# A change to a kernel

A Trainium2 kernel in raw Bass. Each change is traced through the code before it is run; then its result is given, and at the end why.

## The inputs

From the reference program:

~~~python
kernel_name = 'mk_decoder_preln_d1_seqx_r4_f8b758'
~~~

The reference program's inputs, by name, type and shape:

~~~text
x: float32 [16, 128, 256]
ctx_512: float32 [16, 128, 128]
L0_attn_w_qkv: float32 [3072, 256]
L0_attn_w_proj: float32 [256, 1024]
L0_attn_b_proj: float32 [256]
L0_xattn_Wq: float32 [256, 1024]
L0_xattn_Wk: float32 [128, 1024]
L0_xattn_Wv: float32 [128, 1024]
L0_xattn_Wo: float32 [1024, 256]
L0_xattn_bo: float32 [256]
L0_ffn_wi_w: float32 [1024, 256]
L0_ffn_wo_w: float32 [256, 1024]
L0_ffn_lora_As: float32 [8, 16, 256]
L0_ffn_lora_Bs: float32 [8, 1024, 16]
L0_ffn_top_k_indices: int32 [2]
L0_ffn_top_k_values: float32 [2]
~~~

## The kernel

This version passes the check below. Parts that the changes do not touch are left out, as marked.

~~~python
import numpy as np
import concourse.bass as bass
from concourse import mybir
from concourse.alu_op_type import AluOpType as ALU
F32 = mybir.dt.float32
F32R = mybir.dt.float32r
BF16 = mybir.dt.bfloat16
I16 = mybir.dt.int16
I32 = mybir.dt.int32
ACT = mybir.ActivationFunctionType
AX = mybir.AxisListType.X
P = 128
B, NT, D = 16, 128, 256
H, DH = 16, 64
E = H * DH
F = 1024
CTX = 128
RANK = 16
GB = 4
G = B // GB
TOK = GB * NT
KD = D // P
NP = H // 2
NF = F // P
NQ = 4
STEP = 256
QW = E // NQ
FIX = 4096.0
GROW = 1.0 + 2.0 ** -22
LOW = -(8.0 * FIX - 1.0)
EPS = 1e-5
# ... lines 32 to 42 left out
LAG = 3
def build(nc, x, ctxT, wqk, wv, wp, b_proj, wB, bo, wiT, wdT, lora_A, lora_AT, lora_BT, top_i, top_v, out):
    place, mem = sbuf_map(nc)
    def sb(name, shape, dtype, at=None):
        return place(name, shape, dtype, at)[0]
    x_sb = sb("x_sb", [P, B, D], F32)
    region_a = mem["at"]
    wqk_hi = sb("wqk_hi", [P, NP, KD, 2, P], F32R)
    wqk_lo, wqk_at, _ = place("wqk_lo", [P, NP, KD, 2, P], F32R)
    wv_hi = sb("wv_hi", [P, NQ, KD, QW], F32R)
    wv_lo, wv_at, _ = place("wv_lo", [P, NQ, KD, QW], F32R)
    region_p = mem["at"]
    wp_hi = sb("wp_hi", [P, NP, D], F32R)
    wp_lo, wp_at, _ = place("wp_lo", [P, NP, D], F32R)
# ... lines 57 to 59 left out
    wqk_raw = sb("wqk_raw", [P, NP, KD, 2, P], F32, at=wqk_at)
    wv_raw = sb("wv_raw", [P, NQ, KD, QW], F32, at=wv_at)
    wp_raw = sb("wp_raw", [P, NP, D], F32, at=wp_at)
    wB_raw = sb("wB_raw", [P, 6, E], F32, at=wB_at)
    raw_b = sb("raw_b", [P, E], F32)
    xn = sb("xn", [P, GB, D], F32)
    xnT_hi = sb("xnT_hi", [P, KD, TOK], F32R)
    xnT_lo = sb("xnT_lo", [P, KD, TOK], F32R)
# ... lines 68 to 73 left out
    la0_raw, _, nxt = place("la0_raw", [96, D], F32, at=p_at)
    la0, _, nxt = place("la0", [96, D], F32R, at=nxt)
# ... lines 76 to 86 left out
    ident = sb("ident", [P, P], F32)
    ident_b = sb("ident_b", [P, P], BF16)
    bias_a = sb("bias_a", [P, D], F32)
    bn_st = sb("bn_st", [P, GB, 6], F32)
    mv = sb("mv", [P, GB, 2], F32)
    veps = sb("veps", [P, GB], F32)
    rstd = sb("rstd", [P, GB], F32)
    mhalf = sb("mhalf", [P, GB], F32)
    sums = sb("sums", [P, 8], F32)
    rsum = sb("rsum", [P, 2, 8], F32)
    rsc = sb("rsc", [P, 2, 8], F32)
# ... lines 98 to 104 stand in the diff
    cw_lo, cw_at, nxt = place("cw_lo", [P, 4, F], F32R, at=nxt)
    p_f, _, nxt = place("p_f", [P, 2, 8, NT], F32, at=nxt)
    cT_raw, _, nxt = place("cT_raw", [P, TOK], F32, at=nxt)
    cT_hi, _, nxt = place("cT_hi", [P, TOK], F32R, at=nxt)
    cT_lo, _, nxt = place("cT_lo", [P, TOK], F32R, at=nxt)
# ... lines 110 to 113 left out
    wd_hi, wd_lo, wd_raw = (w[:, 2:4, :].rearrange("p a (f d) -> p (a f) d", d=D) for w in (cw_hi, cw_lo, cw_raw))
    lb1T, _, nxt = place("lb1T", [96, F], F32R, at=region_p)
    lb2T, _, nxt = place("lb2T", [96, F], F32R, at=nxt)
    laT_hi, _, nxt = place("laT_hi", [P, KD, P], F32R, at=nxt)
    laT_lo, _, nxt = place("laT_lo", [P, KD, P], F32R, at=nxt)
    lb_raw, _, nxt = place("lb_raw", [96, F], F32, at=nxt)
    la_raw, _, nxt = place("la_raw", [P, KD, 2 * RANK], F32, at=nxt)
# ... lines 121 to 130 left out
    banks = [nc.alloc_psum_tensor(f"bank{i}", [P, 512], F32) for i in range(8)]
    y_ps = banks[0:2]
    proj_ps = banks[2:4]
    s_ps = banks[4:6]
    t_ps = banks[6]
    o_ps = banks[7]
    one_ps = banks[2]
    pT_ps = (banks[3], banks[6])
    low_ps = banks[2]
    up_ps = banks[4:8]
    def sem(name):
        return nc.alloc_semaphore(name)
    ld_x = [None] + [sem(f"ld_x{g}") for g in range(1, G)]
    ld_x0 = [sem(f"ld_x0_{b}") for b in range(GB)]
    ld_qk = [sem(f"ld_qk{s}") for s in range(NP)]
    ld_v = [sem(f"ld_v{q}") for q in range(NQ)]
    lh_qk = [None] + [sem(f"lh_qk{s}") for s in range(1, NP)]
    lh_v = [None] + [sem(f"lh_v{q}") for q in range(1, NQ)]
    lh_wp, lh_wB, lh_wd = (sem(n) for n in ("lh_wp", "lh_wB", "lh_wd"))
    ld_wp, ld_b, ld_bb, ld_top, out_done = (sem(n) for n in ("ld_wp", "ld_b", "ld_bb", "ld_top", "out_done"))
    ld_wB, ld_ctx, ld_idx = sem("ld_wB"), sem("ld_ctx"), sem("ld_idx")
    ld_wi, ld_wd, ld_la, ld_la0, ld_lb = (sem(n) for n in ("ld_wi", "ld_wd", "ld_la", "ld_la0", "ld_lb"))
    g_warm = sem("g_warm")
    w0_hi, w0_lo, w_lo, wB_done, g_tick = sem("w0_hi"), sem("w0_lo"), sem("w_lo"), sem("wB_done"), sem("g_tick")
    b_chi, b_clo, b_blk, b_q, b_k, b_v = (
        sem(n) for n in ("b_chi", "b_clo", "b_blk", "b_q", "b_k", "b_v"))
    b_S, b_mx, b_e, b_rs, b_p, b_T = (sem(n) for n in ("b_S", "b_mx", "b_e", "b_rs", "b_p", "b_T"))
    b_pT, b_av, b_ohi, b_olo, b_pj = (sem(n) for n in ("b_pT", "b_av", "b_ohi", "b_olo", "b_pj"))
    b_z, b_xb, b_x = sem("b_z"), sem("b_xb"), sem("b_x")
    g_la, g_la0, g_lb, cw_done = sem("g_la"), sem("g_la0"), sem("g_lb"), sem("cw_done")
    m_mm, m_out, m_sum, m_hi = (sem(n) for n in ("m_mm", "m_out", "m_sum", "m_hi"))
# ... lines 162 to 171 stand in the diff
    a_av, a_osgn, a_oi, a_ohi, a_olo, a_pj = (sem(n) for n in ("a_av", "a_osgn", "a_oi", "a_ohi", "a_olo", "a_pj"))
    a_z, a_zn, a_zi, a_zf, a_x = (sem(n) for n in ("a_z", "a_zn", "a_zi", "a_zf", "a_x"))
    g_bias = sem("g_bias")
    def wait(eng, s, value):
        if isinstance(value, int) and value <= 0:
            return
        eng.wait_ge(s, value)
    LOW_ORDER = (("qk", 1), ("qk", 2), ("v", 1), ("qk", 3), ("qk", 4), ("v", 2), ("p", 0), ("qk", 5), ("p", 1),
                 ("qk", 6), ("v", 3), ("p", 2), ("qk", 7), ("p", 3))
    def low_count(kind, i):
        return LOW_ORDER.index((kind, i)) + 1
    def low_part(kind, i):
# ... lines 184 to 187 left out
        return (w[:, i, :, :, :].rearrange("p k a c -> p (k a c)") for w in (wqk_raw, wqk_hi, wqk_lo))
    wq_hi, wq_lo = ([w[:, i, :] for i in range(KD)] for w in (wB_hi, wB_lo))
    wk_hi, wk_lo = wB_hi[:, 2, :], wB_lo[:, 2, :]
    wvB_hi, wvB_lo = wB_hi[:, 3, :], wB_lo[:, 3, :]
    wo_hi, wo_lo = (w[:, 4:6, :].rearrange("p a (t d) -> p (a t) d", d=D) for w in (wB_hi, wB_lo))
    with nc.Block() as block:
        @block.sync
        def _(sp):
            def load_x(g):
                sp.dma_start(x_sb[:, g * GB:(g + 1) * GB, :],
                             x[g * GB:(g + 1) * GB].rearrange("b p d -> p b d")).then_inc(ld_x[g], 16)
            for b in range(2):
                sp.dma_start(x_sb[:, b, :], x[b]).then_inc(ld_x0[b], 16)
            sp.dma_start(wqk_raw[:, 0, :, :, :], wqk[:, 0, :, :, :]).then_inc(ld_qk[0], 16)
            sp.wait_ge(ld_qk[0], 16)
            for kind, i in LOW_ORDER:
                if kind == "qk":
                    sp.dma_start(wqk_raw[:, i, :, :, :], wqk[:, i, :, :, :]).then_inc(ld_qk[i], 16)
                elif kind == "v":
                    sp.dma_start(wv_raw[:, i, :, :], wv[:, i, :, :]).then_inc(ld_v[i], 16)
                elif i == 0:
                    sp.dma_start(wp_raw[:, :, :], wp).then_inc(ld_wp, 16)
                if (kind, i) == ("qk", 4):
                    load_x(1)
            sp.dma_start(bias_a[:, :], b_proj.partition_broadcast(P)).then_inc(ld_b, 16)
            for g in range(2, G):
                load_x(g)
            sp.dma_start(bias_b[:, :], bo.partition_broadcast(P)).then_inc(ld_bb, 16)
            sp.dma_start(top_sb[:, :], top_v.partition_broadcast(P)).then_inc(ld_top, 16)
            sp.dma_start(wB_raw[:, :, :], wB).then_inc(ld_wB, 16)
            sp.wait_ge(a_blk, BLOCKS * (G - 1) + 18)
            sp.dma_start(cT_raw[:, :], ctxT[:, 0:TOK]).then_inc(ld_ctx, 16)
            sp.wait_ge(a_blk, BLOCKS * G)
            sp.dma_start(idx_sb[:, :], top_i.rearrange("(a k) -> a k", a=1)).then_inc(ld_idx, 16)
            for g in range(G):
                if g > 0:
                    wait(sp, b_clo, g)
                    sp.dma_start(cT_raw[:, :], ctxT[:, g * TOK:(g + 1) * TOK]).then_inc(ld_ctx, 16)
                else:
                    sp.dma_start(wi_raw[:, :, :], wiT).then_inc(ld_wi, 16)
                    sp.dma_start(wd_raw[:, :, :], wdT).then_inc(ld_wd, 16)
                    sp.wait_ge(a_pj, NP * G)
                    sp.wait_ge(ld_idx, 16)
                    for k in range(2):
                        expert = sp.value_load(idx_sb[0:1, k:k + 1], min_val=0, max_val=lora_AT.shape[0] - 1)
                        sp.dma_start(la_raw[:, :, k * RANK:(k + 1) * RANK],
                                     lora_AT[bass.ds(expert, 1), :, :, :].rearrange("a p k r -> p (a k) r")).then_inc(ld_la, 16)
                        if k == 0:
                            sp.wait_ge(g_la0, 1)
                        for j in range(3):
                            at = 32 * j + k * RANK
                            if k == 0:
                                sp.dma_start(la0_raw[at:at + RANK, :],
# ... lines 241 to 251 stand in the diff
                if kind == "v":
                    nc.gpsimd.dma_start(wv_hi[:, i, :, :], wv[:, i, :, :]).then_inc(lh_v[i], 16)
                elif kind == "qk":
                    nc.gpsimd.dma_start(wqk_hi[:, i, :, :, :], wqk[:, i, :, :, :]).then_inc(lh_qk[i], 16)
                elif i == 0:
                    nc.gpsimd.dma_start(wp_hi[:, :, :], wp).then_inc(lh_wp, 16)
            def minus_high(lo, raw, hi, width):
                for c in range(0, width, STEP):
                    last = nc.gpsimd.tensor_tensor(lo[:, c:c + STEP], raw[:, c:c + STEP], hi[:, c:c + STEP].bitcast(F32),
                                                   ALU.subtract)
                return last
            def make_low(kind, i):
                raw_in, hi_in = {"qk": (ld_qk, lh_qk), "v": (ld_v, lh_v), "p": ((ld_wp,) * 4, (lh_wp,) * 4)}[kind]
                pool.wait_ge(raw_in[i], 16)
                pool.wait_ge(hi_in[i], 16)
                raw, hi, lo = low_part(kind, i)
                minus_high(lo, raw, hi, 512).then_inc(w_lo, 1)
            nc.gpsimd.memset(s_sgn[:, 0, :], 0.0).then_inc(g_warm, 1)
# ... lines 270 to 292 stand in the diff
                nc.gpsimd.tensor_tensor(rsc[:, half, :], rsum[:, half, :], growth[:, :], ALU.mult).then_inc(a_rsc, 1)
                wait(pool, a_T, n - 1)
                wait(pool, a_rsc, n + 1)
                nc.gpsimd.sem_inc(g_tick, 1)
                for t in range(8):
                    i = nc.gpsimd.tensor_scalar(p_int[:, half, t, :], e_sb[:, half, t, :], rsc[:, half, t:t + 1], -0.5,
                                                ALU.mult, ALU.add)
# ... lines 300 to 307 left out
            def a_add_rows(g, j):
# ... lines 309 to 311 left out
                nc.gpsimd.tensor_scalar(raw_b[:, j * TOK:(j + 1) * TOK], zi[:, j, :], LOW, 1.0 / FIX, ALU.max,
                                        ALU.mult).then_inc(a_zf, 1)
                wait(pool, a_zf, count)
                nc.gpsimd.sem_inc(g_tick, 1)
                for b in range(2):
                    xx = x_sb[:, bass.ds((g - 1) * GB + 2 * j + b, 1), :].rearrange("p a d -> p (a d)")
                    i = nc.gpsimd.tensor_tensor(xx, xx, raw_b[:, j * TOK + b * D:j * TOK + (b + 1) * D], ALU.add)
                i.then_inc(a_x, 1)
# ... lines 320 to 329 stand in the diff
                    pool.wait_ge(g_bias, 1)
                if not first and s == 3:
                    a_limited(g, 0)
                if not first and s == 4:
                    a_limited(g, 1)
# ... lines 335 to 341 left out
                if not first and s in (0, 2):
                    chunk = 2 * (g - 1) + s // 2
                    raw, hi, lo = (w[:, bass.ds(chunk, 1), :].rearrange("p a e -> p (a e)") for w in (wB_raw, wB_hi, wB_lo))
                    minus_high(lo, raw, hi, E).then_inc(wB_done, 1)
            inv_std(0, scaled=True)
            for part in LOW_ORDER[0:6]:
                load_high(*part)
            pool.wait_ge(ln_xn, 1)
# ... lines 350 to 375 left out
            def b_weights(n, half):
# ... lines 377 to 379 left out
                for t in range(8):
                    i = nc.gpsimd.tensor_scalar(p_f[:, half, t, :], e_sb[:, half, t, :], rsum[:, half, t:t + 1], 0.0, ALU.mult, ALU.add)
                i.then_inc(b_p, 1)
            def b_add_bias(g, j):
                if j == 0:
                    wait(pool, ln_xn, G + g + 1)
                    if isinstance(g, int):
                        pool.wait_ge(ld_bb, 16)
                nc.gpsimd.sem_inc(g_tick, 1)
                for b in range(2):
                    xx = x_sb[:, bass.ds(g * GB + 2 * j + b, 1), :].rearrange("p a d -> p (a d)")
                    i = nc.gpsimd.tensor_tensor(xx, xx, bias_b[:, :], ALU.add)
                i.then_inc(b_xb, 1)
            def b_add_rows(g, j):
# ... lines 394 to 396 left out
                for b in range(2):
                    xx = x_sb[:, bass.ds((g - 1) * GB + 2 * j + b, 1), :].rearrange("p a d -> p (a d)")
                    i = nc.gpsimd.tensor_tensor(xx, xx, raw_b[:, j * TOK + b * D:j * TOK + (b + 1) * D], ALU.add)
# ... lines 400 to 402 left out
            def merged_sum(c):
                pool.wait_ge(m_out, c + 1)
                kt, cols = merge_chunk(c)
                w = cw_raw[:, kt, cols].rearrange("p a f -> p (a f)")
                for col in range(0, TOK, STEP):
                    i = nc.gpsimd.tensor_tensor(w[:, col:col + STEP], w[:, col:col + STEP], merge[:, col:col + STEP], ALU.add)
                i.then_inc(m_sum, 1)
            def merged_low(c):
                pool.wait_ge(m_hi, c + 1)
                kt, cols = merge_chunk(c)
                lo, raw, hi = (w[:, kt, cols].rearrange("p a f -> p (a f)") for w in (cw_lo, cw_raw, cw_hi))
# ... lines 414 to 416 left out
            def b_slot(g, s, first=False, merging=False):
# ... lines 418 to 427 left out
                if s == 2 and not first and not merging:
                    pool.wait_ge(ld_wd, 16)
                    pool.wait_ge(lh_wd, 16)
                    raw, hi, lo = (w[:, bass.ds(g, 1), :].rearrange("p a f -> p (a f)") for w in (cw_raw, cw_hi, cw_lo))
# ... lines 432 to 436 left out
                if merging:
# ... lines 438 to 449 left out
                    if s == 2:
                        nc.gpsimd.tensor_scalar(lb2T[:, :], lb1T[:, :].bitcast(F32), lora_sign[:, 0:1], 0.0, ALU.mult,
                                                ALU.add).then_inc(g_lb, 1)
# ... lines 453 to 456 left out
            for s in range(NP):
                b_slot(0, s, first=True)
                if s == 0:
                    nc.gpsimd.dma_start(wd_hi[:, :, :], wdT).then_inc(lh_wd, 16)
# ... lines 461 to 494 left out
            for j in range(2):
                xx = x_sb[:, (G - 1) * GB + 2 * j:(G - 1) * GB + 2 * j + 2, :].rearrange("p a d -> p (a d)")
                nc.gpsimd.tensor_tensor(xx, xx, raw_b[:, j * TOK:(j + 1) * TOK], ALU.add).then_inc(b_x, 1)
            for g in range(G - 1):
                inv_std(2 * G + g + 1)
        @block.tensor
        def _(pe):
            def split3(out_, w_pair, m_pair, first, last, **kw):
                (wh, wl), (mh, ml) = w_pair, m_pair
                pe.matmul(out_, wl, mh, start=first, stop=False, **kw)
                pe.matmul(out_, wh, ml, start=False, stop=False, **kw)
                return pe.matmul(out_, wh, mh, start=False, stop=last, **kw)
            pe.wait_ge(g_warm, 1)
            def keep_busy(count):
# ... lines 509 to 515 stand in the diff
                for kt in range(KD):
                    for b in range(GB):
                        last = pe.transpose(proj_ps[kt][:, b * P:(b + 1) * P], xn[:, b, kt * P:(kt + 1) * P],
                                            ident[:, :])
                    last.then_inc(ln_T, 1)
# ... lines 521 to 525 left out
            def a_block(g, m, weights):
                a_block_free(g, m)
                for kt in range(KD):
                    if m == 0 and kt == 1:
                        wait(pe, ln_lo, 2 * g + 2)
                    last = split3(proj_ps[m % 2][:, :], [w[:, kt, :] for w in weights],
                                  [t[:, kt, :] for t in (xnT_hi, xnT_lo)], kt == 0, kt == KD - 1)
                last.then_inc(a_blk, 1)
            def a_rows(g, s):
                m = 3 * s + 2
                a_block_free(g, m)
                for i in range(2):
                    b = 2 * (s % 2) + i
                    for kt in range(KD):
                        last = split3(proj_ps[m % 2][:, i * QW:(i + 1) * QW],
                                      [t[:, kt, b * P:(b + 1) * P] for t in (xnT_hi, xnT_lo)],
                                      [w[:, s // 2, kt, :] for w in (wv_hi, wv_lo)], i == 0 and kt == 0, kt == KD - 1,
# ... lines 543 to 561 left out
            def project_out(n, p, ready, done, weights, y_free, batches=range(GB)):
# ... lines 563 to 565 left out
                for b in batches:
                    first = p == 0 and b % 2 == 0
                    last = split3(y_ps[b // 2][:, (b % 2) * D:(b % 2 + 1) * D],
                                  [t[:, b * P:(b + 1) * P] for t in (oT_hi, oT_lo)],
                                  [w[:, p, :] for w in weights], first, p == NP - 1, skip_group_check=True)
                if GB - 1 in batches:
# ... lines 572 to 580 left out
                                         start=True, stop=True)
                        if b == GB - 1:
                            last.then_inc(a_S, 1)
            def a_slot(g, s, first=False):
                n = NP * g + s
# ... lines 586 to 595 stand in the diff
                        if first:
                            wait(pe, w_lo, low_count("p", p // 2))
                        project_out(n - LAG - 1, p, a_olo, a_pj, (wp_hi, wp_lo), (a_z, 2 * g), batches)
                project(range(GB) if s < NP - 1 else (0, 1, 2))
                if first and s == 0:
                    wait(pe, w0_lo, 2)
                elif first and s % 2 == 0:
                    wait(pe, w_lo, low_count("v", s // 2))
                a_rows(g, s)
                if s == NP - 1:
                    project((3,))
                if lagged:
                    p = (s - LAG) % NP
                    gg = g if s >= LAG else g - 1
# ... lines 610 to 617 stand in the diff
            for s in range(NP):
                a_slot(0, s, first=True)
            with pe.Fori(1, G) as g:
                for s in range(NP):
                    a_slot(g, s)
            pe.wait_ge(wB_done, 6)
            def b_block(g, s, what):
                if what == "q":
                    wait(pe, ln_lo, 2 * (G + g) + 2)
                    wait(pe, b_k, NP * g + s)
                    for kt in range(KD):
                        last = split3(one_ps[:, :], [w[kt][:, s * P:(s + 1) * P] for w in (wq_hi, wq_lo)],
                                      [t[:, kt, :] for t in (xnT_hi, xnT_lo)], kt == 0, kt == KD - 1)
                elif what == "k":
                    wait(pe, b_v, NP * g + s + 1)
                    last = split3(one_ps[:, :], [w[:, s * P:(s + 1) * P] for w in (wk_hi, wk_lo)],
                                  [t[:, :] for t in (cT_hi, cT_lo)], True, True)
                else:
# ... lines 636 to 638 left out
                    col = QW * (s // 2)
                    for i in range(2):
                        b = 2 * (s % 2) + i
                        last = split3(one_ps[:, i * QW:(i + 1) * QW], [t[:, b * P:(b + 1) * P] for t in (cT_hi, cT_lo)],
                                      [w[:, col:col + QW] for w in (wvB_hi, wvB_lo)], i == 0, True,
                                      skip_group_check=True)
                last.then_inc(b_blk, 1)
            def b_transpose(n, half):
                wait(pe, b_p, n + 1)
                if isinstance(n, int) and n == 0:
                    wait(pe, a_aT, NP * G)
                wait(pe, b_pT, n)
                for hh in range(2):
                    for b in range(GB):
                        last = pe.transpose(pT_ps[hh][:, b * P:(b + 1) * P], p_f[:, half, GB * hh + b, :], ident[:, :])
                last.then_inc(b_T, 1)
            def b_attend(n, p, v_count):
                wait(pe, b_pT, n + 1)
                wait(pe, b_v, v_count)
                if isinstance(n, int) and n == 0:
# ... lines 659 to 666 left out
            def b_scores(g, n, s):
                wait(pe, b_q, n + 1)
                wait(pe, b_k, n + 1)
                if isinstance(n, int) and n == 0:
# ... lines 671 to 680 left out
            def b_merge(c):
# ... lines 682 to 684 left out
                kt, half = c // 2, c % 2
                pe.matmul(pT_ps[0][:, :], la0[:, kt * P:(kt + 1) * P], lb1T[:, half * TOK:(half + 1) * TOK],
                          start=True, stop=True).then_inc(m_mm, 1)
            def b_slot(g, s, first=False, drain=False, merging=False):
                n = NP * g + s
                lagged = not (first and s < LAG) and not (drain and s >= LAG)
# ... lines 691 to 699 left out
                def project(batches=range(GB)):
                    p = (s - LAG - 1) % NP
                    if first and s <= LAG:
                        project_out(NP * G + s - LAG - 1, p, a_olo, a_pj, (wp_hi, wp_lo), None, batches)
                    else:
                        project_out(n - LAG - 1, p, b_olo, b_pj, (wo_hi, wo_lo),
                                    (a_z, 2 * G) if first else (b_z, 2 * g), batches)
# ... lines 707 to 714 left out
                if drain:
# ... lines 716 to 718 left out
                    elif s < LAG:
# ... lines 720 to 746 left out
                if s == NP - 1:
# ... lines 748 to 750 left out
                    normed_T(G + g + 1, free)
# ... lines 752 to 759 left out
            def c_low(g, first):
# ... lines 761 to 764 left out
                for kt in range(KD):
                    last = split3(low_ps[:, :], [w[:, kt, :] for w in (laT_hi, laT_lo)],
                                  [t[:, kt, :] for t in (xnT_hi, xnT_lo)], kt == 0, kt == KD - 1)
                last.then_inc(c_t, 1)
            def c_up(g, s):
                if isinstance(g, int) and g == 0:
                    pe.wait_ge(*(((b_e, NP * G),) * 2 + ((b_pT, NP * G), (b_olo, NP * G)))[s % 4])
                wait(pe, c_r1, NF * g + s - 3)
                for kt in range(KD):
                    last = split3(up_ps[s % 4][:, :], [w[:, kt, s * P:(s + 1) * P] for w in (wi_hi, wi_lo)],
                                  [t[:, kt, :] for t in (xnT_hi, xnT_lo)], kt == 0, kt == KD - 1)
# ... lines 776 to 782 left out
            for s in range(LAG):
                b_slot(G, s, drain=True)
            def c_slot(g, s, first=False, last=False, drain=False):
                n = NF * g + s
                if not drain and s > (2 if first else 0):
                    c_up(g, s)
                if s == NF - 1 and not last:
                    normed_T(2 * G + g + 1, lambda: wait(pe, c_tlo, g + 1))
                if not (first and s < 2) and not (drain and s >= 1):
                    c_low_rank(g, (s - 1) % NF, n - 1)
                if not (first and s < 3):
                    p = (s - 3) % NF
                    wait(pe, c_glo, n - 2)
                    if p == 0 and first:
                        wait(pe, b_z, 2 * G)
                    elif p == 0:
                        wait(pe, c_x, 2 * g)
                    for b in range(GB):
                        last = split3(y_ps[b // 2][:, (b % 2) * D:(b % 2 + 1) * D],
# ... lines 802 to 810 stand in the diff
                    c_up(0, 2)
                    b_slot(G, LAG, drain=True)
                elif s == 0 and not drain:
                    c_low(g, False)
                    c_up(g, 0)
            for s in range(NF):
                c_slot(0, s, first=True)
            with pe.Fori(1, G - 1) as g:
                for s in range(NF):
                    c_slot(g, s)
            for s in range(NF):
                c_slot(G - 1, s, last=True)
            for s in range(3):
                c_slot(G, s, drain=True)
        @block.scalar
        def _(act):
            for b in range(2, GB):
                nc.scalar.dma_start(x_sb[:, b, :], x[b]).then_inc(ld_x0[b], 16)
            nc.scalar.dma_start(wv_raw[:, 0, :, :], wv[:, 0, :, :]).then_inc(ld_v[0], 16)
            for kind, raw_in in (("qk", ld_qk[0]), ("v", ld_v[0])):
# ... lines 831 to 833 left out
            def xnT_high(n):
                for kt in range(KD):
                    wait(act, ln_T, 2 * n + kt + 1)
                    nc.scalar.copy(xnT_hi[:, kt, :], proj_ps[kt][:, :]).then_inc(ln_hi, 1)
            def sign_of(g, m):
                wait(act, a_blk, BLOCKS * g + m + 1)
                wait(act, a_ri, BLOCKS * g + m - 1)
                nc.scalar.activation(sgn[:, m % 2, :], proj_ps[m % 2][:, :], ACT.Sign).then_inc(a_sgn, 1)
            def a_weightsT(n):
                wait(act, a_T, n + 1)
                wait(act, a_av, n)
                nc.scalar.activation(aT_sb[:, :, :].rearrange("p a t -> p (a t)"), t_ps[:, :].bitcast(I16),
                                     ACT.Copy, scale=GROW / FIX).then_inc(a_aT, 1)
            def a_exp(n, half, i):
# ... lines 848 to 851 left out
                for j in range(4):
                    t = 4 * i + j
                    last = nc.scalar.activation(e_sb[:, half, t, :], si[:, i, j * P:(j + 1) * P], ACT.Exp,
                                                scale=1.0 / FIX, accum_out=sums[:, t:t + 1])
# ... lines 856 to 892 left out
            def b_y_out(g):
                wait(act, b_pj, NP * g)
                if isinstance(g, int) and g == G:
# ... lines 896 to 898 left out
                for j in range(2):
                    nc.scalar.copy(raw_b[:, j * TOK:(j + 1) * TOK], y_ps[j][:, :]).then_inc(b_z, 1)
            def merged_high(c):
                act.wait_ge(m_sum, c + 1)
                kt, half = c // 2, c % 2
                nc.scalar.copy(cw_hi[:, kt, half * TOK:(half + 1) * TOK],
                               cw_raw[:, kt, half * TOK:(half + 1) * TOK]).then_inc(m_hi, 1)
            def b_slot(g, s, first=False, drain=False, merging=False):
                n = NP * g + s
                lagged = not (first and s < LAG) and not (drain and s >= LAG)
                if not drain:
# ... lines 910 to 925 left out
                if (not (first and s == 0)) and not (drain and s >= 1):
# ... lines 927 to 952 left out
                if s == NP - 1 and not drain:
# ... lines 954 to 966 left out
            for s in range(LAG):
                b_slot(G, s, drain=True)
                if s == 0:
                    c_low_high(0)
            def c_slot(g, s, first=False, last=False, drain=False):
                n = NF * g + s
                if s == NF - 1 and not last:
                    xnT_high(2 * G + g + 1)
                if not (first and s < 1) and not (drain and s >= 1):
                    p = (s - 1) % NF
# ... lines 977 to 979 left out
                if s == 0 and not drain and not first:
                    c_low_high(g)
                if not (first and s < 1) and not (drain and s >= 1):
# ... lines 983 to 985 left out
                    wait(act, c_dn, n - 2)
# ... lines 987 to 989 left out
            for s in range(NF):
                c_slot(0, s, first=True)
            with act.Fori(1, G - 1) as g:
                for s in range(NF):
                    c_slot(g, s)
            for s in range(NF):
                c_slot(G - 1, s, last=True)
            c_slot(G, 0, drain=True)
        @block.vector
        def _(dve):
            V = nc.vector
            def norm_stats(n, g, batches=range(GB)):
                for b in batches:
                    i = V.bn_stats(bn_st[:, b, :], x_sb[:, bass.ds(g * GB + b, 1), :].rearrange("p a d -> p (a d)"))
                if GB - 1 in batches:
                    i.then_inc(ln_bn, 1)
# ... lines 1006 to 1011 stand in the diff
                i.then_inc(ln_mv, 1)
            def norm_apply(n, g, T_count, batches=range(GB)):
                wait(dve, T_count[0], T_count[1])
                wait(dve, g_rstd, n + 1)
# ... lines 1016 to 1022 stand in the diff
                norm_stats(0, 0, (b,))
            dve.wait_ge(ln_bn, 1)
            norm_moments()
            dve.wait_ge(w0_hi, 1)
# ... lines 1027 to 1033 stand in the diff
                    wait(dve, ln_hi, 2 * n + kt + 1)
                    V.tensor_tensor(xnT_lo[:, kt, :], proj_ps[kt][:, :], xnT_hi[:, kt, :].bitcast(F32),
                                    ALU.subtract).then_inc(ln_lo, 1)
            def to_int(g, m):
                wait(dve, a_sgn, BLOCKS * g + m + 1)
                wait(dve, a_fx, BLOCKS * g + m - 1)
                V.scalar_tensor_tensor(ri[:, m % 2, :], sgn[:, m % 2, :], -0.5, proj_ps[m % 2][:, :],
                                       ALU.mult, ALU.add).then_inc(a_ri, 1)
# ... lines 1042 to 1053 stand in the diff
            def v_rows(s):
                return v_sb[:, 2 * (s % 2):2 * (s % 2) + 2, QW * (s // 2):QW * (s // 2) + QW]
            def a_out(n):
                wait(dve, a_osgn, n + 1)
                wait(dve, a_olo, n)
                V.scalar_tensor_tensor(oi[:, :], o_sgn[:, :], -0.5, o_ps[:, :], ALU.mult, ALU.add).then_inc(a_oi, 1)
            def a_out_low(n):
                wait(dve, a_pj, n)
                wait(dve, a_ohi, n + 1)
                V.tensor_tensor(oT_lo[:, :], oi[:, :], oT_hi[:, :].bitcast(F32), ALU.subtract).then_inc(a_olo, 1)
            def a_recip(n, half):
                wait(dve, a_e, 2 * n + 2)
                wait(dve, a_rsc, n - 1)
                V.reciprocal(rsum[:, half, :], sums[:, :]).then_inc(a_rs, 1)
            def y_out(g):
                wait(dve, a_pj, NP * g)
                wait(dve, a_x, 2 * g)
                bias = bias_a[:, :].rearrange("p (a d) -> p a d", a=1).broadcast_to([P, 2, D])
                for j in range(2):
                    V.tensor_tensor(raw_b[:, j * TOK:(j + 1) * TOK].rearrange("p (a d) -> p a d", a=2),
                                    y_ps[j][:, :].rearrange("p (a d) -> p a d", a=2), bias, ALU.add).then_inc(a_z, 1)
            def round_y(g, j):
                count = 2 * (g - 1) + j + 1
                wait(dve, a_zn, count)
                V.scalar_tensor_tensor(zi[:, j, :], raw_b[:, j * TOK:(j + 1) * TOK], GROW, near[:, :], ALU.mult,
                                       ALU.subtract).then_inc(a_zi, 1)
            def between_groups(g, s, first):
# ... lines 1081 to 1083 left out
                if s in (apply_at, 6):
                    norm_apply(g + 1, (g + 1) % G, (ln_T, 2 * g + 2), (0, 1) if s == apply_at else (2, 3))
                if not first and s == LAG:
                    y_out(g)
                if not first and s in (4, 5):
                    round_y(g, s - 4)
# ... lines 1090 to 1096 stand in the diff
                    dve.wait_ge(g_bias, 1)
                    for loaded in ld_x[2:]:
                        dve.wait_ge(loaded, 16)
                between_groups(g, s, first)
                stats_done = s == (3 if first else 1)
                if stats_done:
                    wait(dve, ln_bn, g + 2)
                to_int(g, 3 * s + 2)
# ... lines 1105 to 1117 left out
                for i in range(2):
                    wait(dve, a_ssgn, 2 * n + i + 1)
                    V.scalar_tensor_tensor(si[:, i, :], s_sgn[:, i, :], -0.5, s_ps[i][:, :], ALU.mult,
                                           ALU.add).then_inc(a_si, 1)
                for i in range(2):
                    wait(dve, a_si, 2 * n + i + 1)
                    V.tensor_scalar(si[:, i, :], si[:, i, :], LOW, None, ALU.max).then_inc(a_clip, 1)
            dve.wait_ge(w0_hi, 2)
            raw, hi, lo = low_part("v", 0)
            V.tensor_tensor(lo, raw, hi.bitcast(F32), ALU.subtract).then_inc(w0_lo, 1)
# ... lines 1128 to 1133 left out
            def c_expert0(g, s, n):
                wait(dve, c_u, n + 1)
                wait(dve, c_g, n - 1)
                V.tensor_scalar(hid0[:, s % 2, :], up_ps[s % 4][:, :], 0.0, top_sb[:, 0:1], ALU.max,
                                ALU.mult).then_inc(c_g0, 1)
            def b_v_rows(g, s):
                wait(dve, b_blk, BLOCKS * g + 3 * s + 2)
                V.tensor_copy(v_rows(s), one_ps[:, :].rearrange("p (a c) -> p a c", a=2)).then_inc(b_v, 1)
            def b_k_rows(g, s):
                n = NP * g + s
                if isinstance(n, int) and n < 2:
# ... lines 1145 to 1147 left out
                V.tensor_copy(k_sb[:, s % 2, :], one_ps[:, :]).then_inc(b_k, 1)
            def b_slot(g, s, first=False, drain=False):
                n = NP * g + s
                lagged = not (first and s < LAG) and not (drain and s >= LAG)
                if not drain:
                    if s == 0 and not first:
                        wait(dve, b_chi, g + 1)
                        V.tensor_tensor(cT_lo[:, :], cT_raw[:, :], cT_hi[:, :].bitcast(F32), ALU.subtract).then_inc(b_clo, 1)
                if not drain and s in (5, 6):
                    norm_apply(G + g + 1, (g + 1) % G, (ln_T, 2 * (G + g) + 2), (0, 1) if s == 5 else (2, 3))
                if (not (first and s == 0)) and not (drain and s >= 1):
                    for hh in range(2):
                        wait(dve, b_S, 2 * n - 1 + hh)
                        half = slice(GB * hh, GB * hh + GB)
                        V.tensor_reduce(neg_max[:, half], s_ps[hh][:, :].rearrange("p (a t) -> p a t", a=GB), AX,
# ... lines 1163 to 1165 left out
                if lagged:
# ... lines 1167 to 1170 left out
                    for hh in range(2):
                        i = V.tensor_copy(aT_sb[:, GB * hh:GB * hh + GB, :].rearrange("p a t -> p (a t)"),
                                          pT_ps[hh][:, :])
                    i.then_inc(b_pT, 1)
                if drain and s == LAG - 1:
                    for up in range(2):
                        c_expert0(0, up, up)
                if not drain:
# ... lines 1179 to 1198 left out
                if (not (first and s == 0)) and not (drain and s >= 1):
# ... lines 1200 to 1203 left out
                    V.reciprocal(rsum[:, (s - 1) % 2, :], sums[:, :]).then_inc(b_rs, 1)
                if first and s < LAG:
                    a_out(NP * G + s - LAG)
                if lagged:
                    wait(dve, b_ohi, n - LAG + 1)
                    V.tensor_tensor(oT_lo[:, :], o_ps[:, :], oT_hi[:, :].bitcast(F32), ALU.subtract).then_inc(b_olo, 1)
                if s == NP - 1:
                    xnT_low(G + g + 1)
                if not first and not drain and s == 7:
# ... lines 1213 to 1221 left out
            def c_low_low(g):
                wait(dve, c_thi, g + 1)
                V.tensor_tensor(lowT[32:64, :], low_ps[32:64, :], lowT[32:64, :].bitcast(F32),
                                ALU.subtract).then_inc(c_tlo, 1)
            for s in range(LAG):
                b_slot(G, s, drain=True)
                if s == 1:
                    c_low_low(0)
            def c_slot(g, s, first=False, last=False, drain=False):
                n = NF * g + s
                if not drain:
# ... lines 1233 to 1238 left out
                if not (first and s < 2) and not (drain and s >= 2):
                    p = (s - 2) % NF
                    wait(dve, c_ghi, n - 1)
                    V.tensor_tensor(tile_lo[p % 2][:, :], hid[:, p % 2, :], tile_hi[p % 2][:, :].bitcast(F32),
                                    ALU.subtract).then_inc(c_glo, 1)
                if s == NF - 1 and not last:
                    xnT_low(2 * G + g + 1)
                if not (first and s < 1) and not (drain and s >= 1):
                    p = (s - 1) % NF
                    wait(dve, c_r1, n)
                    wait(dve, c_glo, n - 2)
                    V.scalar_tensor_tensor(hid[:, p % 2, :], relu1[:, :], top_sb[:, 1:2], hid0[:, p % 2, :], ALU.mult,
                                           ALU.add).then_inc(c_g, 1)
# ... lines 1252 to 1258 stand in the diff
                if not drain and not last and s in (0, 1):
                    norm_stats(2 * G + g + 1, (g + 1) % G, (0, 1) if s == 0 else (2, 3))
                if not drain and not last and s in (4, 5):
                    norm_apply(2 * G + g + 1, (g + 1) % G, (ln_T, 2 * (2 * G + g) + 2), (0, 1) if s == 4 else (2, 3))
                if first and s == NF - 1:
                    wait(dve, b_x, 2 * G)
            for s in range(NF):
                c_slot(0, s, first=True)
            with dve.Fori(1, G - 1) as g:
                for s in range(NF):
                    c_slot(g, s)
            for s in range(NF):
                c_slot(G - 1, s, last=True)
            for s in range(3):
                c_slot(G, s, drain=True)
# ... lines 1274 to 1276 left out
def kernel(**inputs):
# ... lines 1278 to 1281 left out
    w_qkv = given["L0_attn_w_qkv"].reshape(3, NP, P, KD, P)
    laid_out = {
# ... lines 1284 to 1286 left out
        "wv": w_qkv[2].reshape(NQ, QW, KD, P).transpose(3, 0, 2, 1),
        "wp": given["L0_attn_w_proj"].reshape(D, NP, P).transpose(2, 1, 0),
        "b_proj": given["L0_attn_b_proj"],
        "wB": np.concatenate([given["L0_xattn_Wq"].reshape(KD, P, E).transpose(1, 0, 2),
                              given["L0_xattn_Wk"][:, None, :], given["L0_xattn_Wv"][:, None, :],
                              given["L0_xattn_Wo"].reshape(NP, P, D).transpose(1, 0, 2).reshape(P, 2, E)], axis=1),
        "bo": given["L0_xattn_bo"],
        "wiT": given["L0_ffn_wi_w"].reshape(F, KD, P).transpose(2, 1, 0),
        "wdT": given["L0_ffn_wo_w"].reshape(D, NF, P).transpose(2, 1, 0),
        "lora_A": given["L0_ffn_lora_As"],
        "lora_AT": given["L0_ffn_lora_As"].reshape(-1, RANK, KD, P).transpose(0, 3, 2, 1),
# ... lines 1298 to 1306 left out
    out = nc.dram_tensor("out", (B, NT, D), F32, kind="ExternalOutput").ap()
# ... lines 1308 to 1310 left out
~~~

## The check

Each version is built for the chip and then run in the instruction-level simulator with its race detector on. The run must end, and the outputs must be finite and agree with the reference within bounds. A version can fail by a data race, a semaphore race, a deadlock, NaN or inf, wrong values, a read of memory that it has not written, or a refusal by the build. The simulator fills memory that was never written with NaN and refuses most reads of bytes that still belong to an earlier tile.

## Change 1, to the kernel above

~~~diff
--- before.py
+++ after.py
@@ -98,7 +98,6 @@
     neg_max = sb("neg_max", [P, 8], F32)
     bias_b = sb("bias_b", [P, D], F32)
     growth = sb("growth", [P, 8], F32)
-    units = sb("units", [P, G + 1, GB], F32)
     lora_sign = sb("lora_sign", [96, 1], F32)
     top_sb = sb("top_sb", [P, 2], F32)
     cw_hi, _, nxt = place("cw_hi", [P, 4, F], F32R, at=region_a)
@@ -162,10 +161,11 @@
     c_t, c_thi, c_tlo, c_u, c_u2 = (sem(n) for n in ("c_t", "c_thi", "c_tlo", "c_u", "c_u2"))
     c_g0, c_r1, c_g, c_ghi, c_glo, c_y0, c_dn, c_x = (
         sem(n) for n in ("c_g0", "c_r1", "c_g", "c_ghi", "c_glo", "c_y0", "c_dn", "c_x"))
-    g_const, g_rstd, g_pow = sem("g_const"), sem("g_rstd"), sem("g_pow")
+    c_y, c_xb = sem("c_y"), sem("c_xb")
+    g_const, g_rstd = sem("g_const"), sem("g_rstd")
     idb = sem("idb")
     ln_bn, ln_mv, ln_xn, ln_T, ln_hi, ln_lo = (sem(n) for n in ("ln_bn", "ln_mv", "ln_xn", "ln_T", "ln_hi", "ln_lo"))
-    g_veps = sem("g_veps")
+    g_veps, ln_x0 = sem("g_veps"), sem("ln_x0")
     a_blk, a_sgn, a_ri, a_fx = sem("a_blk"), sem("a_sgn"), sem("a_ri"), sem("a_fx")
     a_S, a_ssgn, a_si, a_clip, a_e = (sem(n) for n in ("a_S", "a_ssgn", "a_si", "a_clip", "a_e"))
     a_rs, a_rsc, a_p, a_T, a_aT = (sem(n) for n in ("a_rs", "a_rsc", "a_p", "a_T", "a_aT"))
@@ -241,11 +241,14 @@
                                              lora_A[bass.ds(expert, 1), :, :].rearrange("a r d -> (a r) d")).then_inc(ld_la0, 16)
                             sp.dma_start(lb_raw[at:at + RANK, :],
                                          lora_BT[bass.ds(expert, 1), :, :].rearrange("a r f -> (a r) f")).then_inc(ld_lb, 16)
-            for n in range(2 * G):
+            for n in range(2 * G - 2):
                 sp.wait_ge(c_x, n + 1)
                 sp.dma_start(out[2 * n:2 * n + 2].rearrange("b p d -> p b d"),
                              x_sb[:, 2 * n:2 * n + 2, :]).then_inc(out_done, 16)
-            sp.wait_ge(out_done, 16 * 2 * G)
+            for b in range(GB):
+                sp.wait_ge(c_xb, b + 1)
+                sp.dma_start(out[(G - 1) * GB + b], x_sb[:, (G - 1) * GB + b, :]).then_inc(out_done, 16)
+            sp.wait_ge(out_done, 16 * (2 * G - 2 + GB))
         @block.gpsimd
         def _(pool):
             def load_high(kind, i):
@@ -270,23 +273,16 @@
             nc.gpsimd.memset(ident[:, :], 0.0).then_inc(g_const, 1)
             nc.gpsimd.memset(mhalf[:, :], -0.5).then_inc(g_const, 1)
             nc.gpsimd.memset(growth[:, :], FIX * GROW).then_inc(g_const, 1)
-            nc.gpsimd.memset(units[:, 0:G, :], FIX * GROW).then_inc(g_const, 1)
-            nc.gpsimd.memset(units[:, G:G + 1, :], 1.0).then_inc(g_const, 1)
-            pool.wait_ge(g_const, 5)
+            pool.wait_ge(g_const, 3)
             nc.gpsimd.affine_select(out=ident[:, :], in_=ident[:, :], compare_op=ALU.not_equal, fill=1.0,
                                     base=0, pattern=[[-1, P]], channel_multiplier=1).then_inc(g_const, 1)
             def inv_std(n, scaled=False):
                 wait(pool, ln_mv, n + 1)
                 nc.gpsimd.sem_inc(g_tick, 1)
-                nc.gpsimd.tensor_scalar(veps[:, :], mv[:, :, 1], EPS, None, ALU.add).then_inc(g_veps, 1)
+                unit = (FIX * GROW) ** -2.0 if scaled else 1.0
+                nc.gpsimd.tensor_scalar(veps[:, :], mv[:, :, 1], EPS, unit, ALU.add, ALU.mult).then_inc(g_veps, 1)
                 wait(pool, g_veps, n + 1)
-                i = nc.gpsimd.tensor_tensor(rstd[:, :], veps[:, :], mhalf[:, :], ALU.pow)
-                if scaled:
-                    i.then_inc(g_pow, 1)
-                    wait(pool, g_pow, n + 1)
-                    i = nc.gpsimd.tensor_tensor(rstd[:, :], rstd[:, :],
-                                                units[:, bass.ds(n, 1), :].rearrange("p a b -> p (a b)"), ALU.mult)
-                i.then_inc(g_rstd, 1)
+                nc.gpsimd.tensor_tensor(rstd[:, :], veps[:, :], mhalf[:, :], ALU.pow).then_inc(g_rstd, 1)
             def a_weights(n, half):
                 wait(pool, a_rs, n + 1)
                 wait(pool, a_p, n - 1)
@@ -320,10 +316,10 @@
             def a_slot(g, s, first=False, last=False):
                 if first and s == 4:
                     inv_std(g + 1, scaled=True)
+                if not first and s == 1:
+                    inv_std(g + 1, scaled=not last)
                 if not (first and s == 0):
                     a_weights(NP * g + s - 1, (s - 1) % 2)
-                if not first and s == 1:
-                    inv_std(g + 1, scaled=True)
                 if first and s == 5:
                     pool.wait_ge(ld_b, 16)
                     nc.gpsimd.tensor_scalar(bias_a[:, :], bias_a[:, :], FIX, 0.0, ALU.mult, ALU.add).then_inc(g_bias, 1)
@@ -509,7 +505,7 @@
                 for _ in range(count):
                     pe.matmul(t_ps[:, :], s_sgn[:, 0, 0:P], s_sgn[:, 0, :], start=True, stop=True)
             keep_busy(26)
-            pe.wait_ge(g_const, 6)
+            pe.wait_ge(g_const, 4)
             def normed_T(n, prev_reads):
                 wait(pe, ln_xn, n + 1)
                 prev_reads()
@@ -586,10 +582,13 @@
                 lagged = not (first and s < LAG)
                 if lagged:
                     a_transpose(n - LAG, (s - LAG) % 2)
-                if first and s > 0:
-                    wait(pe, w_lo, low_count("qk", s))
-                for i in range(2):
-                    a_block(g, 3 * s + i, [w[:, s, :, i, :] for w in (wqk_hi, wqk_lo)])
+                def block(t, i):
+                    if first and t > 0 and i == 0:
+                        wait(pe, w_lo, low_count("qk", t))
+                    a_block(g, 3 * t + i, [w[:, t, :, i, :] for w in (wqk_hi, wqk_lo)])
+                if not (first and 0 < s <= LAG):
+                    block(s, 0)
+                block(s, 1)
                 def project(batches=range(GB)):
                     if not (first and s <= LAG):
                         p = (s - LAG - 1) % NP
@@ -610,8 +609,15 @@
                     a_attend(n - LAG, p, BLOCKS * gg + 6 * (p // 2) + 6)
                 if s == NP - 1:
                     normed_T(g + 1, lambda: wait(pe, a_ri, BLOCKS * (g + 1)))
+                if first and s < LAG:
+                    block(s + 1, 0)
                 a_scores(n, s, BLOCKS * g + 3 * s + 2)
-            normed_T(0, lambda: None)
+            for b in range(GB):
+                wait(pe, *((ln_xn, 1) if b == GB - 1 else (ln_x0, b + 1)))
+                for kt in range(KD):
+                    last = pe.transpose(proj_ps[kt][:, b * P:(b + 1) * P], xn[:, b, kt * P:(kt + 1) * P], ident[:, :])
+                    if b == GB - 1:
+                        last.then_inc(ln_T, 1)
             keep_busy(5)
             pe.wait_ge(w0_lo, 1)
             pe.wait_ge(idb, 1)
@@ -802,9 +808,12 @@
                                       [t[p % 2][:, b * P:(b + 1) * P] for t in (tile_hi, tile_lo)],
                                       [w[:, p, :] for w in (wd_hi, wd_lo)], p == 0 and b % 2 == 0, p == NF - 1,
                                       skip_group_check=True)
-                        if p == NF - 1 and b == 1:
+                        if p == NF - 1 and drain:
+                            last.then_inc(c_y, 1)
+                        elif p == NF - 1 and b == 1:
                             last.then_inc(c_y0, 1)
-                    last.then_inc(c_dn, 1)
+                    if not (p == NF - 1 and drain):
+                        last.then_inc(c_dn, 1)
                 if s == 0 and first:
                     pe.wait_ge(g_lb, 5)
                     c_low_rank(0, 0, 0)
@@ -1006,6 +1015,10 @@
             def add_rows(gp, j, z, done):
                 xx = x_sb[:, bass.ds(gp * GB + 2 * j, 2), :].rearrange("p a d -> p (a d)")
                 V.tensor_tensor(xx, xx, z, ALU.add).then_inc(done, 1)
+            def add_last_rows(b):
+                wait(dve, c_y, b + 1)
+                xx = x_sb[:, (G - 1) * GB + b, :]
+                V.tensor_tensor(xx, xx, y_ps[b // 2][:, (b % 2) * D:(b % 2 + 1) * D], ALU.add).then_inc(c_xb, 1)
             def norm_moments():
                 for b in range(GB):
                     i = V.bn_aggr(mv[:, b, :], bn_st[:, b, :])
@@ -1016,7 +1029,9 @@
                 for b in batches:
                     i = V.tensor_scalar(xn[:, b, :], x_sb[:, bass.ds(g * GB + b, 1), :].rearrange("p a d -> p (a d)"),
                                         mv[:, b, 0:1], rstd[:, b:b + 1], ALU.subtract, ALU.mult)
-                if GB - 1 in batches:
+                    if isinstance(n, int) and n == 0:
+                        i.then_inc(*((ln_xn, 1) if b == GB - 1 else (ln_x0, 1)))
+                if GB - 1 in batches and not (isinstance(n, int) and n == 0):
                     i.then_inc(ln_xn, 1)
             for b in range(GB):
                 dve.wait_ge(ld_x0[b], 16)
@@ -1027,7 +1042,7 @@
             raw, hi, lo = low_part("qk", 0)
             V.tensor_tensor(lo, raw, hi.bitcast(F32), ALU.subtract).then_inc(w0_lo, 1)
             norm_apply(0, 0, (ln_T, 0))
-            dve.wait_ge(g_const, 6)
+            dve.wait_ge(g_const, 4)
             V.tensor_copy(ident_b[:, :], ident[:, :]).then_inc(idb, 1)
             def xnT_low(n):
                 for kt in range(KD):
@@ -1042,12 +1057,15 @@
             def clipped(g, m, dst, src, scale):
                 wait(dve, a_ri, BLOCKS * g + m + 1)
                 V.tensor_scalar(dst, src, LOW, scale, ALU.max, ALU.mult).then_inc(a_fx, 1)
-            def qk(g, s, n):
+            def qk(g, s, n, first):
                 wait(dve, a_S, 2 * n - 2)
                 m = 3 * s
                 to_int(g, m)
-                to_int(g, m + 1)
+                if not first:
+                    to_int(g, m + 1)
                 clipped(g, m, q_sb[:, s % 2, :], ri[:, m % 2, :], GROW / (FIX * DH ** 0.5))
+                if first:
+                    to_int(g, m + 1)
                 clipped(g, m + 1, k_sb[:, s % 2, :], ri[:, (m + 1) % 2, :], 1.0)
             def v_free(g, s):
                 return NP * (g - 1) + 2 * (s // 2) + 2
@@ -1090,7 +1108,7 @@
             def a_slot(g, s, first=False):
                 n = NP * g + s
                 lagged = not (first and s < LAG)
-                qk(g, s, n)
+                qk(g, s, n, first and s < LAG)
                 if first and s == 2:
                     dve.wait_ge(ld_x[1], 16)
                 if first and s == NP - 1:
@@ -1252,7 +1270,10 @@
                 if not drain and s == 0 and not first:
                     c_low_low(g)
                     c_expert0(g, s, n)
-                if s == 2 and not first:
+                if drain and s == 2:
+                    for b in range(GB):
+                        add_last_rows(b)
+                elif s == 2 and not first:
                     for j in range(2):
                         wait(dve, *((c_y0, g), (c_dn, NF * g))[j])
                         add_rows(g - 1, j, y_ps[j][:, :], c_x)
~~~

### Trace

**Step 1. Hunks in order.**
1. `units` leaves SBUF.
2. `c_y`, `c_xb`, `ln_x0` are added and `g_pow` is removed.
3. The output DMAs: six pairs on `c_x`, then four single batches on `c_xb`.
4. Pool constants: three memsets plus the select. `inv_std` folds the scale into `veps`.
5. Pool `a_slot`: `inv_std` moves ahead of `a_weights` at s = 1, with `scaled=not last`.
6. PE waits `g_const` 4 instead of 6.
7. PE `a_slot`: in the first group `block(s + 1, 0)` moves ahead of `a_scores` for s < 3.
8. PE's first transposes go batch by batch on `ln_x0` / `ln_xn`.
9. PE's last down-projection increments `c_y` per batch, on banks 0 and 1, and drops `c_dn`.
10. DVE gets `add_last_rows`, reading `y_ps`.
11. DVE `norm_apply` for n = 0 increments per batch, and its `g_const` wait becomes 4.
12. DVE `qk` interleaves `to_int` and `clipped` in early slots.
13. DVE's drain slot 2 calls `add_last_rows` four times.

**Step 2. Constants.** The increments are `ident`, `mhalf`, `growth` = 3, then `affine_select` = 4. The waits are 3, then 4 on PE and DVE. No printed wait still asks for 5 or 6.

**Step 3. Does `inv_std` keep its value?** `veps = (var + EPS) * (FIX*GROW)**-2`, and the power -0.5 gives `FIX*GROW/sqrt(var+EPS)`. For a variance near 1, `veps` is about 6e-8, a normal fp32 number. For n = G the old table held 1.0; the new code needs `last` to be true at g = G-1. The parameter existed already, but the calls of Pool's `a_slot` are left out, so this stays unseen. `veps` reuse: `inv_std(n)` waits `ln_mv` n+1. The moments of n come after `norm_apply(n-1)` on DVE, which waited `g_rstd` n, and that increment now sits on the pow that reads `veps`. The removed `g_pow` wait had guarded only the in-place multiply, now gone too.

**Step 4. Can the moved `inv_std` at s = 1 block Pool?** It waits `ln_mv` g+2, and Pool has not yet issued `a_weights(8g)`. PE at slot 1 transposes index 8g-2, whose weights Pool issued in slot 7 of the previous group. The printed DVE work before the moments at slot 1 waits on `a_S`, `a_sgn`, `a_ri`, `a_fx` and `ln_bn`; none needs weights 8g. No cycle shows in the printed lines.

**Step 5. First transposes.** DVE increments `ln_x0` for b = 0, 1, 2 and `ln_xn` for b = 3. PE waits `ln_x0` 1, 2, 3, then `ln_xn` 1. At b = 3, kt = 0 gives `ln_T` 1 and kt = 1 gives 2. ACT reads `proj_ps[0]` after 1 while PE writes `proj_ps[1]`, a different bank. Bank 2 is complete by then, because its b = 3 part is the last one written there. For n = 1 onward, `ln_xn` is incremented as before.

**Step 6. Early blocks on PE.** Group 0, s = 0: m = 0, 1, rows 2, then m = 3, then scores 0. s = 1: m = 4, 5, 6, scores 1. s = 2: m = 7, 8, 9, scores 2. s = 3: m = 10, 11, scores 3. s = 4: m = 12, 13. Every block occurs once and in order, so `a_blk` counts hold. Block m = 3 reuses bank 3, read by `to_int` of m = 1 (`a_ri` 2). That happens in DVE's slot 0 `qk`, ahead of DVE's wait for the signs of scores 0. For m = 6, `a_ri` 5 comes from slot 1's `qk`; for m = 9, `a_ri` 8 comes from slot 2's, which needs `a_S` 2 from scores 0. All were issued earlier. `a_block_free` itself is left out.

**Step 7. Does the earlier `w_lo` wait close a loop with Pool?** Scores 0, 1, 2 now stand behind `w_lo` 1, 2, 4. Pool's weights for score 2 come in its slot 3, so four low parts must be made before them. The `make_low` calls are left out; two a slot would satisfy this. It remains a small unseen risk.

**Step 8. DVE `qk` interleave.** With m = 3: `to_int(3)` makes `a_ri` 4. `clipped(3)` waits 4 and makes `a_fx` 4. `to_int(4)` waits `a_fx` 3, then `clipped(4)` waits `a_ri` 5. `ri` slot 0 was last read by `clipped(2)`, which is `a_fx` 3. The counts agree.

**Step 9. Drain counts.** Drain slots 0, 1, 2 on PE have p = 5, 6, 7. At p = 7, `c_y` goes to 4, and `c_dn` ends at 8G-1 = 31. DVE's old wait for 32 is in the replaced branch. ACT's `wait(act, c_dn, n - 2)` peaks at 30. `c_x` reaches 2(G-1) = 6, matching the six SP waits. SP's final value is 16*(6+4) = 160, with ten DMAs. PE's `c_x` wait peaks at 6. Nothing hangs here.

**Step 10. Who holds the banks while DVE reads?** The writes are `y_ps[b // 2][:, (b % 2) * D:...]`. With D = 256, b = 0 is columns 0..255 and b = 1 is columns 256..511 of `banks[0]`, each bank being 512 fp32 = 2 KiB. PE runs three matmuls for b = 0 and increments `c_y` to 1, then goes directly to three matmuls for b = 1 in the same bank, with no wait between. DVE's `add_last_rows(0)` waits `c_y` 1 and reads `y_ps[0][:, 0:256]` on all 128 partitions. Nothing orders that read against PE's b = 1 writes.

Do disjoint columns excuse it? No: the Trainium skill's page "PSUM — Partial Sum Buffer" says a TensorE write and a VectorE read in one bank and quadrant at once raise a collision, disjoint columns included. The old code signalled `c_y0` only at b = 1 and the second bank after b = 3, so each read began when its bank was complete.

Can timing keep them apart? DVE has already produced `tile_lo` for p = 7 (`c_glo`), which PE needed to start, so DVE is idle at `c_y`. Three further 256-column matmuls outlast a semaphore hop. The same holds on bank 1: `c_y` 3 lets DVE read b = 2 while PE writes b = 3.

**Step 11. Operand legality.** `add_last_rows` takes one PSUM and one SBUF input, both [128, 256], and writes SBUF. `out[(G - 1) * GB + b]` is [128, 256], matching `x_sb[:, 12 + b, :]`. Each output DMA waits for its batch's add.

**Step 12. Weighing.** The values and semaphore totals hold. The fault found is the unordered DVE read of banks 0 and 1 against PE's next batch in the same bank, at the kernel's end. The unseen lines of steps 3 and 7 are lesser risks. The forecast is a PSUM bank conflict, with doubt only about whether the detector counts disjoint columns.

Verdict before the run: it fails with a data race (chance of passing: 32 in 100).

### Result

The version failed with a data race.

~~~text
PsumBankConflict: PSUM bank conflict (core 0): DVE READ(bank0) and the earlier PE WRITE(bank0) both use PSUM bank 0, partitions 0-31, and nothing orders them: the earlier instruction is PE instruction #4309 and engine DVE is only synchronized with PE instructions through #4306.
Prior Instruction I-5022 :  PE Matmult out=[dt.float32@bank0_set+256:[[512, 128], [1, 256]]] in=[dt.float32r@cw_hi_101_set+3840:[[4096, 128], [1, 256]], dt.float32r@oT_hi_77_set+128:[[512, 128], [1, 128]]] start_tensor_calc=False stop_tensor_calc=True tile_size=(128, 128) tile_position=(0, 0)  update:S[c_y]++1
Current Instruction I-8442 : DVE TensorTensor wait:S[c_y]>=1 out=[dt.float32@x_sb_49_set+3072:[[4096, 128], [1, 256]]] in=[dt.float32@x_sb_49_set+3072:[[4096, 128], [1, 256]], dt.float32@bank0_set:[[512, 128], [1, 256]]] op=AluOpType.add  update:S[c_xb]++1
~~~

## Trying a fix

Step 10 found this: PE #4309 is the last matmul of b = 1, columns 256 up of bank0; DVE's add for b = 0 waits only c_y >= 1, hence #4306. The wait must cover both batches of a bank. Banks 0 and 1 share this one line.

~~~diff
--- before.py
+++ after.py
@@ -1017,5 +1017,5 @@
                 V.tensor_tensor(xx, xx, z, ALU.add).then_inc(done, 1)
             def add_last_rows(b):
-                wait(dve, c_y, b + 1)
+                wait(dve, c_y, 2 * (b // 2) + 2)
                 xx = x_sb[:, (G - 1) * GB + b, :]
                 V.tensor_tensor(xx, xx, y_ps[b // 2][:, (b % 2) * D:(b % 2 + 1) * D], ALU.add).then_inc(c_xb, 1)
~~~

The waits become 2, 2, 4, 4, so each bank is complete before DVE reads it, and b = 2 and 3 go to the other bank. PE raises c_y to 4 without waiting for these adds, so no loop arises, and c_xb keeps one increment per batch for the output DMAs. What remains is a fault that the first one may hide: the unseen last flag, or the w_lo order of step 7. Chance of passing: 88 in 100.

The patched version passed the check.

The run confirms that waits of 2, 2, 4, 4 remove the reported conflict and that no other fault shows under this check; the patched version was not run on a chip. The patch cures the fault at both banks. It gives up starting the adds of b = 0 and b = 2 before the bank's second batch, but keeps the per-batch `c_xb` and output DMAs. The left-out-line risks in the forecast did not appear.

## Why change 1 failed

The deciding rule is in the Trainium skill's page "PSUM — Partial Sum Buffer": two engines may not use one bank and quadrant together, disjoint columns included. Before the change each bank was read after its last writer: `c_y0` came after b = 1, and `c_dn` after b = 3. The page records `PSUM_COLLISION` and mostly wrong read data for overlapping accesses, so a chip would be harmed whenever the two overlap. No run shows that overlap here.

The trace in hindsight. The trace's forecast was right, and step 10 decided it. In step 9 the `c_dn` end of 31, the `c_x` peak of 6 and the 160 for `out_done` recount correctly.

Step 3's `last` at g = G-1 and step 7's "two a slot would satisfy this" rested on left-out lines. Step 6 left `a_block_free` unseen, and step 10's remark that three further matmuls outlast a semaphore hop was a guess about timing; the forecast does not need it, since the missing order is enough. The patched version keeps all of those parts unchanged, so under this check neither the `inv_std` scale nor the early `w_lo` waits are faults.

To carry over. When a per-bank completion signal is split into finer per-batch signals, check whether the producer goes on writing the same PSUM bank and quadrant after each signal, because disjoint columns do not separate the accesses of two engines there.
